# A change to a kernel

A Trainium2 kernel in raw Bass. Each change is traced through the code before it is run; then its result is given, and at the end why.

## The inputs

From the reference program:

~~~python
kernel_name = 'mk_seq_preln_d1_jaxref_r8_f9bb3d'
_drawn_inputs = setup_inputs
def setup_inputs(seed: int=0):
    np.random.seed(seed)
    _w = jnp.asarray
    def _L0_attn_setup():
        import jax, jax.numpy as jnp
        import numpy as np
        B, T, D, W = (2, 1024, 256, 128)
        PAD = -1.0
        key = jax.random.key(seed)
        k1, k2, k3 = jax.random.split(key, 3)
        x = jax.random.normal(k1, (B, T, D), jnp.float32)
        w_attn = jax.random.normal(k2, (3 * D, D), jnp.float32) * 0.02
        w_o = jax.random.normal(k3, (D, D), jnp.float32) * 0.02
        return {'x': x, 'w_attn': w_attn, 'w_o': w_o}
    _L0_attn_in = _L0_attn_setup()
    def _L0_ffn_setup():
        import jax, jax.numpy as jnp
        import numpy as np
        EPS = 1e-08
        def _quantize(w):
            gamma = jnp.mean(jnp.abs(w))
            return jnp.clip(jnp.round(w / (gamma + EPS)), -1.0, 1.0)
        def _bitlinear(x, w):
            return jnp.matmul(x, _quantize(w).T)
        key = jax.random.key(seed)
        k1, k2, k3, k4 = jax.random.split(key, 4)
        d, h = (256, 704)
        x = jax.random.normal(k1, (4, 256, d), dtype=jnp.float32)
        w1 = jax.random.normal(k2, (h, d), dtype=jnp.float32)
        w2 = jax.random.normal(k3, (h, d), dtype=jnp.float32)
        w3 = jax.random.normal(k4, (d, h), dtype=jnp.float32)
        return {'x': x, 'w1': w1, 'w2': w2, 'w3': w3}
    _L0_ffn_in = _L0_ffn_setup()
    _d = {'L0_attn_x': _L0_attn_in['x'], 'L0_attn_w_attn': _L0_attn_in['w_attn'], 'L0_attn_w_o': _L0_attn_in['w_o'], 'L0_ffn_w1': _L0_ffn_in['w1'], 'L0_ffn_w2': _L0_ffn_in['w2'], 'L0_ffn_w3': _L0_ffn_in['w3']}
    _x0 = _d['L0_attn_x']
    _d['L0_attn_x'] = jax.random.normal(jax.random.fold_in(jax.random.key(seed), 1), (8, 512, 256), dtype=_x0.dtype)
    del _x0
    return _d
def setup_inputs(seed=0):
    import zlib
    import numpy as np
    out = dict(_drawn_inputs(seed))
    spreads = {}
    factors = {'L0_attn_w_attn': 8.0, 'L0_attn_w_o': 8.0}
    for name, (base, spread) in spreads.items():
        noise = np.random.default_rng([zlib.crc32(name.encode()), seed]).standard_normal(out[name].shape)
        drawn = base * np.exp(spread * noise) if base else spread * noise
        out[name] = jnp.asarray(drawn.astype(out[name].dtype))
    for name, factor in factors.items():
        out[name] = (out[name] * factor).astype(out[name].dtype)
    return out
~~~

## The kernel

This version passes the check below. Parts that the changes do not touch are left out, as marked.

~~~python
from contextlib import ExitStack
import concourse.bass as bass
from concourse import mybir
P = 128
F32 = mybir.dt.float32
F32R = mybir.dt.float32r
BF16 = mybir.dt.bfloat16
ALU = mybir.AluOpType
ACT = mybir.ActivationFunctionType
AX_X = mybir.AxisListType.X
LN_EPS = 1e-5
QUANT_EPS = 1e-8
BIG = 3.4028234663852886e38
ZT, UV, SC, YA, XT, X2T = range(6)
A_USES = 12
FIRST_TURNS = {(0, XT): 0, (0, ZT): 2, (0, SC): 4, (0, UV): 6, (1, XT): 8, (0, YA): 10, (1, ZT): 12, (1, UV): 14,
               (0, X2T): 16}
FIRST_HIGHS = {(0, XT): 0, (0, ZT): 2, (0, UV): 4, (1, XT): 6, (1, ZT): 8, (1, UV): 10, (0, X2T): 12}
def turn_of(b, stage, last):
    if isinstance(b, int) and (b, stage) in FIRST_TURNS:
        return FIRST_TURNS[b, stage]
    if stage == XT:
        return b * A_USES - 2
    if stage == X2T:
        return b * A_USES + (10 if isinstance(b, int) and b == last else 12)
    return b * A_USES + 2 + 2 * stage
def highs_of(b, stage, last):
    if isinstance(b, int) and (b, stage) in FIRST_HIGHS:
# ... lines 29 to 34 left out
def build(nc, x, w_attn, w_o, w1, w2, w3, out):
    B, T, D = x.shape
    H = w1.shape[0]
    NB = T // P
    KD = D // P
    HC = H // P
    TAIL = H - HC * P
    assert NB == 4 and KD == 2 and TAIL == 64 and T == 512
    XB = NB * D
    NCH = 2 * HC + 1
    NU = HC + 1
    PS = 2
    WINDOW = float(P)
    x_dram = x.rearrange("b (j p) d -> p b j d", p=P)
    out_dram = out.rearrange("b (j p) d -> p b j d", p=P)
    with ExitStack() as ctx:
        def sb(name, shape, dt=F32):
            return ctx.enter_context(nc.sbuf_tensor(name, shape, dt))
        def bank(name):
            return ctx.enter_context(nc.psum_tensor(name, [P, 512], F32))
        def sem(name):
            return ctx.enter_context(nc.semaphore(name))
# ... lines 57 to 60 left out
        w12_n = sb("w12_n", [P, NCH, D])
        w3_n = sb("w3_n", [P, KD, H])
        m_hi, m_lo = sb("m_hi", [P, KD, D], F32R), sb("m_lo", [P, KD, D], F32R)
        wvo_hi, wvo_lo = sb("wvo_hi", [P, KD, D], F32R), sb("wvo_lo", [P, KD, D], F32R)
        above12, below12 = sb("above12", [P, NCH, D], BF16), sb("below12", [P, NCH, D], BF16)
        H3 = (HC + 1) * P
        above3, below3 = sb("above3", [P, KD, H3], BF16), sb("below3", [P, KD, H3], BF16)
        w12T = sb("w12T", [P, KD, NCH, P], F32R)
        w3T = sb("w3T", [P, HC + 1, D], F32R)
        abs_part = sb("abs_part", [P, 3 * PS])
        abs_total = sb("abs_total", [P, 3])
        thr, nthr = sb("thr", [P, 4]), sb("nthr", [P, 4])
        ident = sb("ident", [P, P])
        ident_bf, nident_bf = sb("ident_bf", [P, P], BF16), sb("nident_bf", [P, P], BF16)
        ones = sb("ones", [P, P])
# ... lines 76 to 79 left out
        mv1, mv2 = sb("mv1", [P, NB, 2]), sb("mv2", [P, NB, 2])
        veps1, veps2 = sb("veps1", [P, NB]), sb("veps2", [P, NB])
        rstd1, rstd2 = sb("rstd1", [P, NB]), sb("rstd2", [P, NB])
        xn1, xn2 = sb("xn1", [P, NB, D]), sb("xn2", [P, NB, D])
        xT_hi, xT_lo = sb("xT_hi", [P, KD, T], F32R), sb("xT_lo", [P, KD, T], F32R)
        x2T_hi, x2T_lo = sb("x2T_hi", [P, KD, T], F32R), sb("x2T_lo", [P, KD, T], F32R)
        z_hi, z_lo = sb("z_hi", [P, KD, T], F32R), sb("z_lo", [P, KD, T], F32R)
# ... lines 87 to 97 left out
        d_bank = [bank("d_bank0"), bank("d_bank1")]
        prep_bank = [up_bank[0][0], up_bank[0][1], up_bank[1][0], up_bank[1][1]]
        x_loaded = sem("x_loaded")
        wat_loaded, wo_loaded, wv_loaded = sem("wat_loaded"), sem("wo_loaded"), sem("wv_loaded")
        w1_loaded, w2_loaded, w3_loaded = sem("w1_loaded"), sem("w2_loaded"), sem("w3_loaded")
        zeroed, consts_ready, caps_ready = sem("zeroed"), sem("consts_ready"), sem("caps_ready")
        comp_full = sem("comp_full")
        comp_hi, comp_done = sem("comp_hi"), sem("comp_done")
        wo_turned = sem("wo_turned")
        part_zeroed, part_ready = sem("part_zeroed"), sem("part_ready")
        total_ready, thr_ready = sem("total_ready"), sem("thr_ready")
        ternary_ready, below3_ready = sem("ternary_ready"), sem("below3_ready")
        prep_full, prep_drained = sem("prep_full"), sem("prep_drained")
        stats1_done, mv1_ready, veps1_ready, rstd1_ready, xn1_ready = (
            sem("stats1_done"), sem("mv1_ready"), sem("veps1_ready"), sem("rstd1_ready"), sem("xn1_ready"))
        stats2_done, mv2_ready, veps2_ready, rstd2_ready, xn2_ready = (
            sem("stats2_done"), sem("mv2_ready"), sem("veps2_ready"), sem("rstd2_ready"), sem("xn2_ready"))
        a_full = sem("a_full")
        a_hi = sem("a_hi")
# ... lines 117 to 122 left out
        stored = sem("stored")
        waits_alone = sem("waits_alone")
        block = ctx.enter_context(nc.Block())
        def wait_alone(eng, what, count):
            eng.wait_ge(what, count)
            eng.sem_inc(waits_alone, 1)
        def low_of(n):
            if n < HC:
                return hid_lo[:, n, :], hid[:, n % 2, :], hid_hi[:, n, :]
            return tail_st[0:TAIL, :], hid[0:TAIL, n % 2, :], tail_hi[0:TAIL, :]
        def xblk(b, j, n=1):
            return xs[:, bass.ds(b * XB + j * D, n * D)]
        @block.sync
        def _(sp):
            sp.dma_start(xblk(0, 0, NB).rearrange("p (j d) -> p j d", j=NB), x_dram[:, 0]).then_inc(x_loaded, 16)
            sp.dma_start(w12_n[:, 0:HC, :], w1[0:HC * P, :].rearrange("(c p) d -> p c d", p=P)).then_inc(w1_loaded, 16)
            sp.dma_start(w12_n[TAIL:P, 2 * HC, :], w1[HC * P:H, :]).then_inc(w1_loaded, 16)
            sp.wait_ge(x_loaded, 16)
            sp.dma_start(xblk(1, 0, NB).rearrange("p (j d) -> p j d", j=NB), x_dram[:, 1]).then_inc(x_loaded, 16)
            sp.dma_start(w12_n[:, HC:2 * HC, :], w2[0:HC * P, :].rearrange("(c p) d -> p c d", p=P)).then_inc(w2_loaded, 16)
            sp.dma_start(w12_n[0:TAIL, 2 * HC, :], w2[HC * P:H, :]).then_inc(w2_loaded, 16)
            sp.dma_start(w3_n[:, :, :], w3.rearrange("(c p) h -> p c h", p=P)).then_inc(w3_loaded, 16)
            with sp.Fori(2, B) as i:
                sp.wait_ge(x_loaded, 16 * i)
                dst = xs[:, bass.ds(i * XB, XB)].rearrange("p (j d) -> p j d", j=NB)
                src = x_dram[:, bass.ds(i, 1)].rearrange("p o j d -> p (o j) d")
                sp.dma_start(dst, src).then_inc(x_loaded, 16)
            with sp.Fori(0, B) as i:
                sp.wait_ge(out_ready, 2 * i + 2)
                dst = out_dram[:, bass.ds(i, 1)].rearrange("p o j d -> p (o j) d")
                src = xs[:, bass.ds(i * XB, XB)].rearrange("p (j d) -> p j d", j=NB)
# ... lines 154 to 156 left out
        def _(pe):
            def a_take(b, stage, h, need=None):
                drained = turn_of(b, stage, B - 1) + h - 1
                if need is not None:
                    b0 = b if isinstance(b, int) else 3
                    if turn_of(b0, need, B - 1) + 2 > turn_of(b0, stage, B - 1) + h - 1:
                        drained = turn_of(b, need, B - 1) + 2
                if not (isinstance(drained, int) and drained <= 0):
                    pe.wait_ge(a_drained, drained)
                return a_bank[h]
            def turn(b, stage, xn, xn_ready):
                for k in range(KD):
                    bk = a_take(b, stage, k)
                    for j in range(NB):
                        if k == 0:
                            pe.wait_ge(xn_ready, b * NB + j + 1)
                        last = pe.transpose(bk[:, j * P:(j + 1) * P], xn[:, j, k * P:(k + 1) * P], ident[:, :])
                    last.then_inc(a_full, 1)
            def three(out_ap, terms):
                n = len(terms) * 3
                at = 0
                for lh, ll, rh, rl in terms:
                    for l, r in ((lh, rh), (lh, rl), (ll, rh)):
                        last = pe.matmul(out_ap, l, r, start=(at == 0), stop=(at == n - 1))
                        at += 1
                return last
            def z_products(b):
                for m in range(KD):
                    bk = a_take(b, ZT, m, need=XT)
                    ms = slice(m * P, (m + 1) * P)
                    three(bk[:, :], [(m_hi[:, k, ms], m_lo[:, k, ms], xT_hi[:, k, :], xT_lo[:, k, :])
                                     for k in range(KD)]).then_inc(a_full, 1)
            def u_products(b):
                for h in range(2):
                    bk = a_take(b, UV, h)
                    for j in (2 * h, 2 * h + 1):
                        js = slice(j * P, (j + 1) * P)
                        last = three(bk[:, (j % 2) * D:(j % 2 + 1) * D],
                                     [(xT_hi[:, k, js], xT_lo[:, k, js], wvo_hi[:, k, :], wvo_lo[:, k, :])
                                      for k in range(KD)])
                    last.then_inc(a_full, 1)
            def scores(b):
                for h, parts in enumerate(([(0, 0, 0), (1, P, 2 * P)], [(3, 2 * P, 0), (2, 2 * P, 2 * P)])):
                    bk = a_take(b, SC, h, need=ZT)
                    for j, q0, c0 in parts:
                        js, qs = slice(j * P, (j + 1) * P), slice(q0, q0 + 2 * P)
                        last = three(bk[:, c0:c0 + 2 * P],
                                     [(xT_hi[:, k, js], xT_lo[:, k, js], z_hi[:, k, qs], z_lo[:, k, qs])
                                      for k in range(KD)])
                    last.then_inc(a_full, 1)
            AT = {(0, 0): (0, 0), (0, 1): (0, P), (1, 1): (0, 2 * P), (1, 2): (0, 3 * P),
                  (3, 3): (1, P), (2, 2): (1, 2 * P), (2, 3): (1, 3 * P)}
            def attend(b):
                for h in range(2):
                    bk = a_take(b, YA, h, need=UV)
                    pe.wait_ge(at_lo_ready, b * 2 + h + 1)
                    for i in (2 * h, 2 * h + 1):
                        terms = []
                        for j in ([i - 1] if i else []) + [i]:
                            g, c = AT[(j, i)]
                            terms.append((at_hi[:, g, c:c + P], at_lo[:, g, c:c + P], u_hi[:, j, :], u_lo[:, j, :]))
                        last = three(bk[:, (i % 2) * D:(i % 2 + 1) * D], terms)
                    last.then_inc(a_full, 1)
# ... lines 220 to 248 left out
                                         skip_group_check=True)
                    if n == NU - 1 and j % 2 == 1:
                        last.then_inc(d_full, 1)
            def turn_ternary(fills):
                for n, blocks in fills:
                    if n >= 4:
                        pe.wait_ge(prep_drained, n - 3)
                    for q, (hi, lo) in enumerate(blocks):
                        o = prep_bank[n % 4][:, q * P:(q + 1) * P]
                        pe.matmul(o, hi, ident_bf[:, :], start=True, stop=False)
                        last = pe.matmul(o, lo, nident_bf[:, :], start=False, stop=True)
                    last.then_inc(prep_full, 1)
            def compose(bk, lhs, rhs):
                for k in range(KD):
                    for c in range(KD):
                        last = pe.matmul(bk[:, k * D:(k + 1) * D], lhs(c)[:, k * P:(k + 1) * P], rhs(c),
                                         start=(c == 0), stop=(c == KD - 1))
                last.then_inc(comp_full, 1)
            blocks = [(above12[:, c, k * P:(k + 1) * P], below12[:, c, k * P:(k + 1) * P])
                      for k in range(KD) for c in range(NCH)]
            fills12 = [(n, blocks[4 * n:4 * n + 4]) for n in range((len(blocks) + 3) // 4)]
            blocks = [(above3[:, k, c * P:(c + 1) * P], below3[:, k, c * P:(c + 1) * P])
                      for c in range(HC + 1) for k in range(KD)]
            fills3 = [(len(fills12) + n, blocks[4 * n:4 * n + 4]) for n in range(len(blocks) // 4)]
            pe.wait_ge(wat_loaded, 16)
            compose(d_bank[0], lambda c: wat[:, c, :], lambda c: wat[:, KD + c, :])
            pe.wait_ge(consts_ready, 1)
            turn(0, XT, xn1, xn1_ready)
            pe.wait_ge(wo_loaded, 16)
            for e in range(KD):
                for c in range(KD):
                    last = pe.transpose(d_bank[1][:, e * D + c * P:e * D + (c + 1) * P], wo_n[:, c, e * P:(e + 1) * P],
                                        ident[:, :])
            last.then_inc(comp_full, 1)
            pe.wait_ge(comp_done, 1)
            z_products(0)
            pe.wait_ge(wo_turned, 1)
            pe.wait_ge(wv_loaded, 16)
            compose(d_bank[0], lambda c: wat[:, 2 * KD + c, :], lambda c: woT[:, c, :])
            scores(0)
            pe.wait_ge(comp_done, 2)
            u_products(0)
            pe.wait_ge(part_ready, 6)
            pe.matmul(d_bank[1][:, 0:3 * PS], ones[:, :], abs_part[:, :], start=True, stop=True).then_inc(comp_full, 1)
            turn(1, XT, xn1, xn1_ready)
            attend(0)
            z_products(1)
            u_products(1)
            pe.wait_ge(consts_ready, 3)
            pe.wait_ge(ternary_ready, 4)
            turn_ternary(fills12[:2])
            pe.wait_ge(ternary_ready, 6)
            turn_ternary(fills12[2:4])
            turn(0, X2T, xn2, xn2_ready)
            turn_ternary(fills12[4:])
            pe.wait_ge(ternary_ready, 8)
            pe.wait_ge(below3_ready, 2)
            turn_ternary(fills3)
            pe.wait_ge(prep_drained, len(fills12) + len(fills3))
            def step(a, f, ahead, begun=False):
                if not begun:
                    z_products(a)
                up(f, 0)
                if not begun:
                    u_products(a)
                up(f, 1)
                up(f, 2)
                scores(a)
                up(f, 3)
                up(f, 4)
                attend(a)
                down(f, 0)
                up(f, 5)
                if ahead:
                    turn(a + 1, XT, xn1, xn1_ready)
# ... lines 324 to 345 left out
        def _(act):
            def high_pair(b, stage, dst, halves=range(2)):
                for h in halves:
                    act.wait_ge(a_full, turn_of(b, stage, B - 1) + h + 1)
                    act.activation(dst(h), a_bank[h][:, :], ACT.Copy).then_inc(a_hi, 1)
            def x_high(b):
                high_pair(b, XT, lambda k: xT_hi[:, k, :])
            def z_high(b):
                high_pair(b, ZT, lambda m: z_hi[:, m, :])
            def u_high(b, halves=range(2)):
                high_pair(b, UV, lambda h: u_hi[:, 2 * h:2 * h + 2, :].rearrange("p j d -> p (j d)"), halves)
            def x2_high(b):
                high_pair(b, X2T, lambda k: x2T_hi[:, k, :])
            def squares(b, h):
                cols = slice(0, 512) if h == 0 else slice(P, 512)
                act.wait_ge(a_drained, turn_of(b, SC, B - 1) + h + 1)
                if not (isinstance(b, int) and b == 0):
                    act.wait_ge(at_lo_ready, b * 2 + h - 1)
                act.activation(sc_sq[:, h, cols], sc_pos[:, h, cols], ACT.Square, scale=1.0 / WINDOW).then_inc(sq_ready, 1)
                act.activation(at_hi[:, h, cols], sc_pos[:, h, cols], ACT.Square, scale=1.0 / WINDOW).then_inc(at_hi_ready, 1)
# ... lines 366 to 374 left out
            def hid_high(b, n):
                act.wait_ge(hid_ready, b * NU + n + 1)
                if n < HC:
                    act.activation(hid_hi[:, n, :], hid[:, n % 2, :], ACT.Copy).then_inc(hid_hi_ready, 1)
                else:
                    act.activation(tail_hi[0:TAIL, :], hid[0:TAIL, n % 2, :], ACT.Copy).then_inc(hid_hi_ready, 1)
            def tail_stack(b):
                act.activation(tail_st[TAIL:P, :], hid[0:TAIL, HC % 2, :], ACT.Copy).then_inc(hid_hi_ready, 1)
            def drain_ternary(ns):
                for n in ns:
                    act.wait_ge(prep_full, n + 1)
                    nb12 = KD * NCH
                    if n < (nb12 + 3) // 4:
                        lo, hi = 4 * n, min(4 * n + 4, nb12)
                        dst = w12T[:, :, :, :].rearrange("p k c q -> p (k c q)")[:, lo * P:hi * P]
                    else:
                        lo = 4 * (n - (nb12 + 3) // 4)
                        hi = lo + 4
                        dst = w3T[:, :, :].rearrange("p c d -> p (c d)")[:, lo * P:hi * P]
                    act.activation(dst, prep_bank[n % 4][:, 0:(hi - lo) * P], ACT.Copy).then_inc(prep_drained, 1)
            def abs_sums(col, c0, rows):
                flat = w12_n[:, :, :].rearrange("p c d -> p (c d)")
                for at, c, n, rs in ((0, c0, HC, slice(0, P)), (1, 2 * HC, 1, rows)):
                    act.activation(above12[rs, c:c + n, :].rearrange("p c d -> p (c d)"), flat[rs, c * D:(c + n) * D], ACT.Abs,
                                   accum_out=abs_part[rs, col + at:col + at + 1]).then_inc(part_ready, 1)
            act.dma_start(wat[:, 0:2 * KD, :], w_attn[0:2 * D, :].rearrange("(c p) d -> p c d", p=P)).then_inc(wat_loaded, 16)
            act.dma_start(wo_n[:, :, :], w_o.rearrange("(c p) d -> p c d", p=P)).then_inc(wo_loaded, 16)
            act.dma_start(wat[:, 2 * KD:3 * KD, :], w_attn[2 * D:3 * D, :].rearrange("(c p) d -> p c d", p=P))\
               .then_inc(wv_loaded, 16)
            act.wait_ge(comp_full, 1)
            act.activation(m_hi[:, :, :].rearrange("p k d -> p (k d)"), d_bank[0][:, :], ACT.Copy).then_inc(comp_hi, 1)
            x_high(0)
            act.wait_ge(comp_full, 2)
            act.activation(woT[:, :, :].rearrange("p k d -> p (k d)"), d_bank[1][:, :], ACT.Copy).then_inc(wo_turned, 1)
            act.wait_ge(part_zeroed, 1)
            act.wait_ge(w1_loaded, 32)
            abs_sums(0, 0, slice(TAIL, P))
            z_high(0)
            act.wait_ge(comp_full, 3)
            act.activation(wvo_hi[:, :, :].rearrange("p k d -> p (k d)"), d_bank[0][:, :], ACT.Copy).then_inc(comp_hi, 1)
            squares(0, 0)
            squares(0, 1)
            act.wait_ge(w2_loaded, 32)
            abs_sums(PS, HC, slice(0, TAIL))
            u_high(0)
            act.wait_ge(w3_loaded, 16)
            for k in range(KD):
                act.activation(above3[:, k, 0:H], w3_n[:, k, :], ACT.Abs, accum_out=abs_part[:, 2 * PS + k:2 * PS + k + 1])\
                   .then_inc(part_ready, 1)
            x_high(1)
            z_high(1)
            u_high(1)
            drain_ternary(range(4))
            x2_high(0)
            drain_ternary(range(4, 9))
            def step(a, f, ahead, begun=False):
                if not begun:
                    z_high(a)
# ... lines 433 to 438 left out
                for n in (1, 2):
                    gates(f, n)
                    hid_high(f, n)
                squares(a, 0)
                squares(a, 1)
                for n in (3, 4):
                    gates(f, n)
# ... lines 446 to 466 left out
        def _(dve):
            def block_stats(b, stats, stats_done, blocks=range(NB)):
                for j in blocks:
                    dve.bn_stats(stats[:, j, :], xblk(b, j)).then_inc(stats_done, 1)
            def moments(b, stats, stats_done, mv, mv_ready, blocks=range(NB)):
                wait_alone(dve, stats_done, b * NB + blocks[-1] + 1)
                for j in blocks:
                    dve.bn_aggr(mv[:, j, :], stats[:, j, :]).then_inc(mv_ready, 1)
            def normalise(b, mv, rstd, rstd_ready, xn, xn_ready, blocks=range(NB)):
                pieces = NB // len(blocks)
                dve.wait_ge(rstd_ready, b * pieces + blocks[0] * pieces // NB + 1)
                for j in blocks:
                    dve.tensor_scalar(xn[:, j, :], xblk(b, j), mv[:, j, 0:1], rstd[:, j:j + 1],
                                      ALU.subtract, ALU.mult).then_inc(xn_ready, 1)
            def low(b, stage, h, hi, dst):
                dve.wait_ge(a_hi, highs_of(b, stage, B - 1) + h + 1)
                dve.tensor_tensor(dst, a_bank[h][:, :], hi.bitcast(F32), ALU.subtract).then_inc(a_drained, 1)
            def x_low(b):
                for k in range(KD):
                    low(b, XT, k, xT_hi[:, k, :], xT_lo[:, k, :])
            def z_low(b):
                for m in range(KD):
                    low(b, ZT, m, z_hi[:, m, :], z_lo[:, m, :])
            def u_low(b):
                for h in range(2):
                    hs = slice(2 * h, 2 * h + 2)
                    low(b, UV, h, u_hi[:, hs, :].rearrange("p j d -> p (j d)"),
                        u_lo[:, hs, :].rearrange("p j d -> p (j d)"))
            def x2_low(b):
                for k in range(KD):
                    low(b, X2T, k, x2T_hi[:, k, :], x2T_lo[:, k, :])
            def mask(b, h):
                dve.wait_ge(a_full, turn_of(b, SC, B - 1) + h + 1)
                if not (isinstance(b, int) and b == 0):
                    dve.wait_ge(at_hi_ready, b * 2 + h - 1)
                cap = cap01[:, :, :, :].rearrange("p a c q -> p (a c q)") if h == 0 else \
                    cap23[:, :, :].rearrange("p a q -> p (a q)")
                cols = slice(0, 512) if h == 0 else slice(P, 512)
                dve.scalar_tensor_tensor(out=sc_pos[:, h, cols], in0=a_bank[h][:, cols], scalar=0.0, in1=cap,
                                         op0=ALU.max, op1=ALU.min).then_inc(a_drained, 1)
            def add_attention(b):
                for h in range(2):
                    dve.wait_ge(a_full, turn_of(b, YA, B - 1) + h + 1)
                    dve.tensor_tensor(xblk(b, 2 * h, 2), a_bank[h][:, :], xblk(b, 2 * h, 2), ALU.add).then_inc(a_drained, 1)
                    if h == 1:
                        moments(b, stats2, stats2_done, mv2, mv2_ready, (0, 1))
                    wait_alone(dve, a_drained, turn_of(b, YA, B - 1) + h + 1)
                    block_stats(b, stats2, stats2_done, (2 * h, 2 * h + 1))
                moments(b, stats2, stats2_done, mv2, mv2_ready, (2, 3))
            def hidden(b, n):
                dve.wait_ge(gate_ready, b * NU + n + 1)
                if not (isinstance(b, int) and b == 0 and n < 2):
                    dve.wait_ge(hid_lo_ready, b * NU + n - 1)
                if n == HC % 2 and not (isinstance(b, int) and b == 0):
                    dve.wait_ge(hid_hi_ready, b * (NU + 1))
                rows = slice(0, P) if n < HC else slice(0, TAIL)
                dve.tensor_tensor(hid[rows, n % 2, :], up_bank[n % 2][1 if n < HC else 0][rows, :], gate[rows, n % 2, :],
                                  ALU.mult).then_inc(hid_ready, 1)
# ... lines 525 to 534 left out
            dve.tensor_tensor(m_lo[:, :, :].rearrange("p k d -> p (k d)"), d_bank[0][:, :],
                              m_hi[:, :, :].rearrange("p k d -> p (k d)").bitcast(F32), ALU.subtract).then_inc(comp_done, 1)
            x_low(0)
            dve.wait_ge(x_loaded, 32)
            block_stats(1, stats1, stats1_done)
            moments(1, stats1, stats1_done, mv1, mv1_ready)
            z_low(0)
            normalise(1, mv1, rstd1, rstd1_ready, xn1, xn1_ready)
            dve.wait_ge(comp_hi, 2)
            dve.tensor_tensor(wvo_lo[:, :, :].rearrange("p k d -> p (k d)"), d_bank[0][:, :],
                              wvo_hi[:, :, :].rearrange("p k d -> p (k d)").bitcast(F32), ALU.subtract).then_inc(comp_done, 1)
            dve.wait_ge(caps_ready, 4)
            mask(0, 0)
            mask(0, 1)
            u_low(0)
            dve.wait_ge(comp_full, 4)
            dve.tensor_reduce(abs_total[:, :], d_bank[1][:, 0:3 * PS].rearrange("p (w c) -> p w c", w=3), AX_X,
                              ALU.add).then_inc(total_ready, 1)
            dve.wait_ge(total_ready, 1)
            half_mean, half_eps = 0.5 / (H * D), 0.5 * QUANT_EPS
            for t, sign in ((thr, 1.0), (nthr, -1.0)):
                dve.tensor_scalar(t[:, 0:3], abs_total[:, :], sign * half_mean, sign * half_eps, ALU.mult, ALU.add)\
                   .then_inc(thr_ready, 1)
                for rows, c in ((slice(TAIL, P), 0), (slice(0, TAIL), 1)):
                    dve.tensor_scalar(t[rows, 3:4], abs_total[rows, c:c + 1], sign * half_mean, sign * half_eps,
                                      ALU.mult, ALU.add).then_inc(thr_ready, 1)
            dve.wait_ge(thr_ready, 6)
            def ternary(above, below, src, c):
                dve.tensor_scalar(above, src, thr[:, c:c + 1], None, ALU.is_gt).then_inc(ternary_ready, 1)
                if below is not None:
                    dve.tensor_scalar(below, src, nthr[:, c:c + 1], None, ALU.is_lt).then_inc(ternary_ready, 1)
            ternary(above12[:, 0:HC, :], below12[:, 0:HC, :], w12_n[:, 0:HC, :], 0)
            x_low(1)
            add_attention(0)
            ternary(above12[:, HC:2 * HC, :], below12[:, HC:2 * HC, :], w12_n[:, HC:2 * HC, :], 1)
            z_low(1)
            normalise(0, mv2, rstd2, rstd2_ready, xn2, xn2_ready, (0, 1))
            normalise(0, mv2, rstd2, rstd2_ready, xn2, xn2_ready, (2, 3))
            ternary(above12[:, 2 * HC, :], below12[:, 2 * HC, :], w12_n[:, 2 * HC, :], 3)
            u_low(1)
            x2_low(0)
            ternary(above3[:, :, 0:H], None, w3_n[:, :, :], 2)
            ternary(above3[:, :, H:H3], None, w3_n[:, :, HC * P:H], 2)
            def step(a, f, ahead, begun=False):
                if not begun:
                    z_low(a)
                hidden(f, 0)
                if ahead:
                    wait_alone(dve, x_loaded, 16 * a + 32)
                    block_stats(a + 1, stats1, stats1_done)
                    moments(a + 1, stats1, stats1_done, mv1, mv1_ready)
# ... lines 586 to 593 left out
                hidden(f, 3)
                hidden(f, 4)
                add_attention(a)
                normalise(a, mv2, rstd2, rstd2_ready, xn2, xn2_ready, (0, 1))
                hidden(f, 5)
                normalise(a, mv2, rstd2, rstd2_ready, xn2, xn2_ready, (2, 3))
                if ahead:
                    x_low(a + 1)
                x2_low(a)
# ... lines 603 to 616 left out
        def _(pool):
# ... lines 618 to 625 left out
            def inv_std2(b):
                for piece in range(2):
                    inv_std(b * 2 + piece, mv2, mv2_ready, veps2, veps2_ready, rstd2, rstd2_ready, 2, piece)
# ... lines 629 to 650 left out
            before = dict(compare_op=ALU.is_ge, fill=0.0, base=0, channel_multiplier=1)
            pool.affine_select(out=cap01[:, :, 0, :], in_=cap01[:, :, 0, :], pattern=[[0, 2], [1, P]], **same).then_inc(caps_ready, 1)
            pool.affine_select(out=cap01[:, :, 1, :], in_=cap01[:, :, 1, :], pattern=[[0, 2], [-1, P]], **before).then_inc(caps_ready, 1)
            pool.affine_select(out=cap23[:, 0:2, :], in_=cap23[:, 0:2, :], pattern=[[0, 2], [1, P]], **same).then_inc(caps_ready, 1)
            pool.affine_select(out=cap23[:, 2, :], in_=cap23[:, 2, :], pattern=[[-1, P]], **before).then_inc(caps_ready, 1)
            pool.wait_ge(consts_ready, 1)
            pool.tensor_copy(ident_bf[:, :], ident[:, :]).then_inc(consts_ready, 1)
            pool.tensor_scalar(nident_bf[:, :], ident[:, :], -1.0, None, ALU.mult).then_inc(consts_ready, 1)
            inv_std1(1)
            at_low(0)
            pool.wait_ge(w3_loaded, 16)
            pool.wait_ge(thr_ready, 6)
            pool.tensor_scalar(below3[:, :, H:H3], w3_n[:, :, HC * P:H], nthr[:, 2:3], None, ALU.is_lt)\
                .then_inc(below3_ready, 1)
            inv_std2(0)
            pool.tensor_scalar(below3[:, :, 0:H], w3_n[:, :, :], nthr[:, 2:3], None, ALU.is_lt).then_inc(below3_ready, 1)
            def step(a, f, ahead):
                hid_low(f, 0)
# ... lines 669 to 683 left out
_INS = ['L0_attn_x', 'L0_attn_w_attn', 'L0_attn_w_o', 'L0_ffn_w1', 'L0_ffn_w2', 'L0_ffn_w3']
def kernel(**inputs):
# ... lines 686 to 691 left out
    for name in _INS:
        a = _np.ascontiguousarray(inputs[name])
        arrays[f"in_{name}_dram"] = a
        args.append(nc.dram_tensor(f"in_{name}_dram", a.shape, _mybir.dt.from_np(a.dtype), kind="ExternalInput").ap())
    shape = inputs['L0_attn_x'].shape
    args.append(nc.dram_tensor("out_0_dram", shape, _mybir.dt.float32, kind="ExternalOutput").ap())
# ... lines 698 to 701 left out
~~~

## The check

Each version is built for the chip and then run in the instruction-level simulator with its race detector on. The run must end, and the outputs must be finite and agree with the reference within bounds. A version can fail by a data race, a semaphore race, a deadlock, NaN or inf, wrong values, a read of memory that it has not written, or a refusal by the build. The simulator fills memory that was never written with NaN and refuses most reads of bytes that still belong to an earlier tile.

## Change 1, to the kernel above

~~~diff
--- before.py
+++ after.py
@@ -13,7 +13,7 @@
 BIG = 3.4028234663852886e38
 ZT, UV, SC, YA, XT, X2T = range(6)
 A_USES = 12
-FIRST_TURNS = {(0, XT): 0, (0, ZT): 2, (0, SC): 4, (0, UV): 6, (1, XT): 8, (0, YA): 10, (1, ZT): 12, (1, UV): 14,
+FIRST_TURNS = {(0, XT): 0, (0, ZT): 2, (0, UV): 4, (1, XT): 6, (0, SC): 8, (1, ZT): 10, (0, YA): 12, (1, UV): 14,
                (0, X2T): 16}
 FIRST_HIGHS = {(0, XT): 0, (0, ZT): 2, (0, UV): 4, (1, XT): 6, (1, ZT): 8, (1, UV): 10, (0, X2T): 12}
 def turn_of(b, stage, last):
@@ -107,6 +107,7 @@
         part_zeroed, part_ready = sem("part_zeroed"), sem("part_ready")
         total_ready, thr_ready = sem("total_ready"), sem("thr_ready")
         ternary_ready, below3_ready = sem("ternary_ready"), sem("below3_ready")
+        tails_ready = sem("tails_ready")
         prep_full, prep_drained = sem("prep_full"), sem("prep_drained")
         stats1_done, mv1_ready, veps1_ready, rstd1_ready, xn1_ready = (
             sem("stats1_done"), sem("mv1_ready"), sem("veps1_ready"), sem("rstd1_ready"), sem("xn1_ready"))
@@ -126,6 +127,23 @@
         def wait_alone(eng, what, count):
             eng.wait_ge(what, count)
             eng.sem_inc(waits_alone, 1)
+        nb12 = KD * NCH
+        FILLS12 = [(0, 4), (NCH + 1, NCH + HC)] + [(4, 8), (8, 12)] + [(NCH + HC, NCH + HC + 4), (NCH + HC + 4, nb12)]
+        N_FILLS = len(FILLS12) + KD * (HC + 1) // 4
+        def fill_range(n):
+            lo = 4 * (n - len(FILLS12))
+            return FILLS12[n] if n < len(FILLS12) else (lo, lo + 4)
+        def prep_bank_of(n):
+            return prep_bank[n % 4] if n < len(FILLS12) else d_bank[(n - len(FILLS12)) % 2]
+        def ternary_blocks(n):
+            lo, hi = fill_range(n)
+            if n < len(FILLS12):
+                return [(above12[:, c, k * P:(k + 1) * P], below12[:, c, k * P:(k + 1) * P])
+                        for k, c in (divmod(i, NCH) for i in range(lo, hi))]
+            return [(above3[:, k, c * P:(c + 1) * P], below3[:, k, c * P:(c + 1) * P])
+                    for c, k in (divmod(i, KD) for i in range(lo, hi))]
+        def xT_of(b):
+            return (x2T_hi, x2T_lo) if isinstance(b, int) and b == 0 else (xT_hi, xT_lo)
         def low_of(n):
             if n < HC:
                 return hid_lo[:, n, :], hid[:, n % 2, :], hid_hi[:, n, :]
@@ -135,9 +153,9 @@
         @block.sync
         def _(sp):
             sp.dma_start(xblk(0, 0, NB).rearrange("p (j d) -> p j d", j=NB), x_dram[:, 0]).then_inc(x_loaded, 16)
+            sp.wait_ge(x_loaded, 16)
             sp.dma_start(w12_n[:, 0:HC, :], w1[0:HC * P, :].rearrange("(c p) d -> p c d", p=P)).then_inc(w1_loaded, 16)
             sp.dma_start(w12_n[TAIL:P, 2 * HC, :], w1[HC * P:H, :]).then_inc(w1_loaded, 16)
-            sp.wait_ge(x_loaded, 16)
             sp.dma_start(xblk(1, 0, NB).rearrange("p (j d) -> p j d", j=NB), x_dram[:, 1]).then_inc(x_loaded, 16)
             sp.dma_start(w12_n[:, HC:2 * HC, :], w2[0:HC * P, :].rearrange("(c p) d -> p c d", p=P)).then_inc(w2_loaded, 16)
             sp.dma_start(w12_n[0:TAIL, 2 * HC, :], w2[HC * P:H, :]).then_inc(w2_loaded, 16)
@@ -181,27 +199,30 @@
                         at += 1
                 return last
             def z_products(b):
+                x_hi, x_lo = xT_of(b)
                 for m in range(KD):
                     bk = a_take(b, ZT, m, need=XT)
                     ms = slice(m * P, (m + 1) * P)
-                    three(bk[:, :], [(m_hi[:, k, ms], m_lo[:, k, ms], xT_hi[:, k, :], xT_lo[:, k, :])
+                    three(bk[:, :], [(m_hi[:, k, ms], m_lo[:, k, ms], x_hi[:, k, :], x_lo[:, k, :])
                                      for k in range(KD)]).then_inc(a_full, 1)
             def u_products(b):
+                x_hi, x_lo = xT_of(b)
                 for h in range(2):
                     bk = a_take(b, UV, h)
                     for j in (2 * h, 2 * h + 1):
                         js = slice(j * P, (j + 1) * P)
                         last = three(bk[:, (j % 2) * D:(j % 2 + 1) * D],
-                                     [(xT_hi[:, k, js], xT_lo[:, k, js], wvo_hi[:, k, :], wvo_lo[:, k, :])
+                                     [(x_hi[:, k, js], x_lo[:, k, js], wvo_hi[:, k, :], wvo_lo[:, k, :])
                                       for k in range(KD)])
                     last.then_inc(a_full, 1)
             def scores(b):
+                x_hi, x_lo = xT_of(b)
                 for h, parts in enumerate(([(0, 0, 0), (1, P, 2 * P)], [(3, 2 * P, 0), (2, 2 * P, 2 * P)])):
                     bk = a_take(b, SC, h, need=ZT)
                     for j, q0, c0 in parts:
                         js, qs = slice(j * P, (j + 1) * P), slice(q0, q0 + 2 * P)
                         last = three(bk[:, c0:c0 + 2 * P],
-                                     [(xT_hi[:, k, js], xT_lo[:, k, js], z_hi[:, k, qs], z_lo[:, k, qs])
+                                     [(x_hi[:, k, js], x_lo[:, k, js], z_hi[:, k, qs], z_lo[:, k, qs])
                                       for k in range(KD)])
                     last.then_inc(a_full, 1)
             AT = {(0, 0): (0, 0), (0, 1): (0, P), (1, 1): (0, 2 * P), (1, 2): (0, 3 * P),
@@ -249,12 +270,12 @@
                                          skip_group_check=True)
                     if n == NU - 1 and j % 2 == 1:
                         last.then_inc(d_full, 1)
-            def turn_ternary(fills):
-                for n, blocks in fills:
+            def turn_ternary(ns):
+                for n in ns:
                     if n >= 4:
-                        pe.wait_ge(prep_drained, n - 3)
-                    for q, (hi, lo) in enumerate(blocks):
-                        o = prep_bank[n % 4][:, q * P:(q + 1) * P]
+                        pe.wait_ge(prep_drained, n - 3 if n < len(FILLS12) + 2 else n - 1)
+                    for q, (hi, lo) in enumerate(ternary_blocks(n)):
+                        o = prep_bank_of(n)[:, q * P:(q + 1) * P]
                         pe.matmul(o, hi, ident_bf[:, :], start=True, stop=False)
                         last = pe.matmul(o, lo, nident_bf[:, :], start=False, stop=True)
                     last.then_inc(prep_full, 1)
@@ -264,47 +285,43 @@
                         last = pe.matmul(bk[:, k * D:(k + 1) * D], lhs(c)[:, k * P:(k + 1) * P], rhs(c),
                                          start=(c == 0), stop=(c == KD - 1))
                 last.then_inc(comp_full, 1)
-            blocks = [(above12[:, c, k * P:(k + 1) * P], below12[:, c, k * P:(k + 1) * P])
-                      for k in range(KD) for c in range(NCH)]
-            fills12 = [(n, blocks[4 * n:4 * n + 4]) for n in range((len(blocks) + 3) // 4)]
-            blocks = [(above3[:, k, c * P:(c + 1) * P], below3[:, k, c * P:(c + 1) * P])
-                      for c in range(HC + 1) for k in range(KD)]
-            fills3 = [(len(fills12) + n, blocks[4 * n:4 * n + 4]) for n in range(len(blocks) // 4)]
+            def abs_sum(c0, c1):
+                pe.matmul(d_bank[1][:, c0:c1], ones[:, :], abs_part[:, c0:c1], start=True, stop=True).then_inc(comp_full, 1)
             pe.wait_ge(wat_loaded, 16)
             compose(d_bank[0], lambda c: wat[:, c, :], lambda c: wat[:, KD + c, :])
             pe.wait_ge(consts_ready, 1)
-            turn(0, XT, xn1, xn1_ready)
             pe.wait_ge(wo_loaded, 16)
             for e in range(KD):
                 for c in range(KD):
                     last = pe.transpose(d_bank[1][:, e * D + c * P:e * D + (c + 1) * P], wo_n[:, c, e * P:(e + 1) * P],
                                         ident[:, :])
             last.then_inc(comp_full, 1)
-            pe.wait_ge(comp_done, 1)
-            z_products(0)
+            turn(0, XT, xn1, xn1_ready)
             pe.wait_ge(wo_turned, 1)
             pe.wait_ge(wv_loaded, 16)
+            pe.wait_ge(comp_done, 1)
             compose(d_bank[0], lambda c: wat[:, 2 * KD + c, :], lambda c: woT[:, c, :])
-            scores(0)
+            z_products(0)
             pe.wait_ge(comp_done, 2)
             u_products(0)
+            turn(1, XT, xn1, xn1_ready)
+            scores(0)
+            pe.wait_ge(part_ready, 4)
+            abs_sum(0, 2 * PS)
+            z_products(1)
+            attend(0)
             pe.wait_ge(part_ready, 6)
-            pe.matmul(d_bank[1][:, 0:3 * PS], ones[:, :], abs_part[:, :], start=True, stop=True).then_inc(comp_full, 1)
-            turn(1, XT, xn1, xn1_ready)
-            attend(0)
-            z_products(1)
+            pe.wait_ge(total_ready, 1)
+            abs_sum(2 * PS, 3 * PS)
             u_products(1)
             pe.wait_ge(consts_ready, 3)
+            pe.wait_ge(ternary_ready, 2)
+            turn_ternary((0, 1))
+            turn(0, X2T, xn2, xn2_ready)
             pe.wait_ge(ternary_ready, 4)
-            turn_ternary(fills12[:2])
-            pe.wait_ge(ternary_ready, 6)
-            turn_ternary(fills12[2:4])
-            turn(0, X2T, xn2, xn2_ready)
-            turn_ternary(fills12[4:])
-            pe.wait_ge(ternary_ready, 8)
-            pe.wait_ge(below3_ready, 2)
-            turn_ternary(fills3)
-            pe.wait_ge(prep_drained, len(fills12) + len(fills3))
+            pe.wait_ge(tails_ready, 2)
+            turn_ternary(range(2, len(FILLS12)))
+            pe.wait_ge(prep_drained, len(FILLS12))
             def step(a, f, ahead, begun=False):
                 if not begun:
                     z_products(a)
@@ -312,11 +329,17 @@
                 if not begun:
                     u_products(a)
                 up(f, 1)
+                if begun:
+                    pe.wait_ge(ternary_ready, 6)
+                    pe.wait_ge(below3_ready, 2)
+                    turn_ternary(range(len(FILLS12), N_FILLS))
                 up(f, 2)
                 scores(a)
                 up(f, 3)
                 up(f, 4)
                 attend(a)
+                if begun:
+                    pe.wait_ge(prep_drained, N_FILLS)
                 down(f, 0)
                 up(f, 5)
                 if ahead:
@@ -349,7 +372,7 @@
                     act.wait_ge(a_full, turn_of(b, stage, B - 1) + h + 1)
                     act.activation(dst(h), a_bank[h][:, :], ACT.Copy).then_inc(a_hi, 1)
             def x_high(b):
-                high_pair(b, XT, lambda k: xT_hi[:, k, :])
+                high_pair(b, XT, lambda k: xT_of(b)[0][:, k, :])
             def z_high(b):
                 high_pair(b, ZT, lambda m: z_hi[:, m, :])
             def u_high(b, halves=range(2)):
@@ -383,15 +406,11 @@
             def drain_ternary(ns):
                 for n in ns:
                     act.wait_ge(prep_full, n + 1)
-                    nb12 = KD * NCH
-                    if n < (nb12 + 3) // 4:
-                        lo, hi = 4 * n, min(4 * n + 4, nb12)
-                        dst = w12T[:, :, :, :].rearrange("p k c q -> p (k c q)")[:, lo * P:hi * P]
-                    else:
-                        lo = 4 * (n - (nb12 + 3) // 4)
-                        hi = lo + 4
-                        dst = w3T[:, :, :].rearrange("p c d -> p (c d)")[:, lo * P:hi * P]
-                    act.activation(dst, prep_bank[n % 4][:, 0:(hi - lo) * P], ACT.Copy).then_inc(prep_drained, 1)
+                    lo, hi = fill_range(n)
+                    dst = w12T[:, :, :, :].rearrange("p k c q -> p (k c q)") if n < len(FILLS12) else \
+                        w3T[:, :, :].rearrange("p c d -> p (c d)")
+                    act.activation(dst[:, lo * P:hi * P], prep_bank_of(n)[:, 0:(hi - lo) * P], ACT.Copy)\
+                       .then_inc(prep_drained, 1)
             def abs_sums(col, c0, rows):
                 flat = w12_n[:, :, :].rearrange("p c d -> p (c d)")
                 for at, c, n, rs in ((0, c0, HC, slice(0, P)), (1, 2 * HC, 1, rows)):
@@ -403,30 +422,30 @@
                .then_inc(wv_loaded, 16)
             act.wait_ge(comp_full, 1)
             act.activation(m_hi[:, :, :].rearrange("p k d -> p (k d)"), d_bank[0][:, :], ACT.Copy).then_inc(comp_hi, 1)
-            x_high(0)
             act.wait_ge(comp_full, 2)
             act.activation(woT[:, :, :].rearrange("p k d -> p (k d)"), d_bank[1][:, :], ACT.Copy).then_inc(wo_turned, 1)
+            x_high(0)
             act.wait_ge(part_zeroed, 1)
             act.wait_ge(w1_loaded, 32)
             abs_sums(0, 0, slice(TAIL, P))
-            z_high(0)
             act.wait_ge(comp_full, 3)
             act.activation(wvo_hi[:, :, :].rearrange("p k d -> p (k d)"), d_bank[0][:, :], ACT.Copy).then_inc(comp_hi, 1)
+            z_high(0)
+            u_high(0)
+            x_high(1)
+            act.wait_ge(w2_loaded, 32)
+            abs_sums(PS, HC, slice(0, TAIL))
             squares(0, 0)
             squares(0, 1)
-            act.wait_ge(w2_loaded, 32)
-            abs_sums(PS, HC, slice(0, TAIL))
-            u_high(0)
+            z_high(1)
             act.wait_ge(w3_loaded, 16)
             for k in range(KD):
                 act.activation(above3[:, k, 0:H], w3_n[:, k, :], ACT.Abs, accum_out=abs_part[:, 2 * PS + k:2 * PS + k + 1])\
                    .then_inc(part_ready, 1)
-            x_high(1)
-            z_high(1)
             u_high(1)
-            drain_ternary(range(4))
+            drain_ternary((0, 1))
             x2_high(0)
-            drain_ternary(range(4, 9))
+            drain_ternary(range(2, len(FILLS12)))
             def step(a, f, ahead, begun=False):
                 if not begun:
                     z_high(a)
@@ -439,6 +458,8 @@
                 for n in (1, 2):
                     gates(f, n)
                     hid_high(f, n)
+                    if begun and n == 1:
+                        drain_ternary(range(len(FILLS12), N_FILLS))
                 squares(a, 0)
                 squares(a, 1)
                 for n in (3, 4):
@@ -472,8 +493,7 @@
                 wait_alone(dve, stats_done, b * NB + blocks[-1] + 1)
                 for j in blocks:
                     dve.bn_aggr(mv[:, j, :], stats[:, j, :]).then_inc(mv_ready, 1)
-            def normalise(b, mv, rstd, rstd_ready, xn, xn_ready, blocks=range(NB)):
-                pieces = NB // len(blocks)
+            def normalise(b, mv, rstd, rstd_ready, xn, xn_ready, blocks=range(NB), pieces=1):
                 dve.wait_ge(rstd_ready, b * pieces + blocks[0] * pieces // NB + 1)
                 for j in blocks:
                     dve.tensor_scalar(xn[:, j, :], xblk(b, j), mv[:, j, 0:1], rstd[:, j:j + 1],
@@ -483,9 +503,9 @@
                 dve.tensor_tensor(dst, a_bank[h][:, :], hi.bitcast(F32), ALU.subtract).then_inc(a_drained, 1)
             def x_low(b):
                 for k in range(KD):
-                    low(b, XT, k, xT_hi[:, k, :], xT_lo[:, k, :])
-            def z_low(b):
-                for m in range(KD):
+                    low(b, XT, k, xT_of(b)[0][:, k, :], xT_of(b)[1][:, k, :])
+            def z_low(b, chunks=range(KD)):
+                for m in chunks:
                     low(b, ZT, m, z_hi[:, m, :], z_lo[:, m, :])
             def u_low(b):
                 for h in range(2):
@@ -538,43 +558,50 @@
             dve.wait_ge(x_loaded, 32)
             block_stats(1, stats1, stats1_done)
             moments(1, stats1, stats1_done, mv1, mv1_ready)
-            z_low(0)
-            normalise(1, mv1, rstd1, rstd1_ready, xn1, xn1_ready)
             dve.wait_ge(comp_hi, 2)
             dve.tensor_tensor(wvo_lo[:, :, :].rearrange("p k d -> p (k d)"), d_bank[0][:, :],
                               wvo_hi[:, :, :].rearrange("p k d -> p (k d)").bitcast(F32), ALU.subtract).then_inc(comp_done, 1)
+            z_low(0, (0,))
+            normalise(1, mv1, rstd1, rstd1_ready, xn1, xn1_ready, (0, 1))
+            z_low(0, (1,))
+            normalise(1, mv1, rstd1, rstd1_ready, xn1, xn1_ready, (2, 3))
+            u_low(0)
+            x_low(1)
             dve.wait_ge(caps_ready, 4)
             mask(0, 0)
             mask(0, 1)
-            u_low(0)
-            dve.wait_ge(comp_full, 4)
-            dve.tensor_reduce(abs_total[:, :], d_bank[1][:, 0:3 * PS].rearrange("p (w c) -> p w c", w=3), AX_X,
-                              ALU.add).then_inc(total_ready, 1)
-            dve.wait_ge(total_ready, 1)
-            half_mean, half_eps = 0.5 / (H * D), 0.5 * QUANT_EPS
-            for t, sign in ((thr, 1.0), (nthr, -1.0)):
-                dve.tensor_scalar(t[:, 0:3], abs_total[:, :], sign * half_mean, sign * half_eps, ALU.mult, ALU.add)\
-                   .then_inc(thr_ready, 1)
-                for rows, c in ((slice(TAIL, P), 0), (slice(0, TAIL), 1)):
-                    dve.tensor_scalar(t[rows, 3:4], abs_total[rows, c:c + 1], sign * half_mean, sign * half_eps,
-                                      ALU.mult, ALU.add).then_inc(thr_ready, 1)
+            def thresholds(w0, w1, count):
+                dve.wait_ge(comp_full, 3 + count)
+                dve.tensor_reduce(abs_total[:, w0:w1], d_bank[1][:, w0 * PS:w1 * PS].rearrange("p (w c) -> p w c", c=PS), AX_X,
+                                  ALU.add).then_inc(total_ready, 1)
+                dve.wait_ge(total_ready, count)
+                half_mean, half_eps = 0.5 / (H * D), 0.5 * QUANT_EPS
+                for t, sign in ((thr, 1.0), (nthr, -1.0)):
+                    dve.tensor_scalar(t[:, w0:w1], abs_total[:, w0:w1], sign * half_mean, sign * half_eps, ALU.mult, ALU.add)\
+                       .then_inc(thr_ready, 1)
+                    if w0 == 0:
+                        for rows, c in ((slice(TAIL, P), 0), (slice(0, TAIL), 1)):
+                            dve.tensor_scalar(t[rows, 3:4], abs_total[rows, c:c + 1], sign * half_mean, sign * half_eps,
+                                              ALU.mult, ALU.add).then_inc(thr_ready, 1)
+            def compare(out, src, t, c, op):
+                dve.tensor_scalar(out, src, t[:, c:c + 1], None, op).then_inc(ternary_ready, 1)
+            thresholds(0, 2, 1)
             dve.wait_ge(thr_ready, 6)
-            def ternary(above, below, src, c):
-                dve.tensor_scalar(above, src, thr[:, c:c + 1], None, ALU.is_gt).then_inc(ternary_ready, 1)
-                if below is not None:
-                    dve.tensor_scalar(below, src, nthr[:, c:c + 1], None, ALU.is_lt).then_inc(ternary_ready, 1)
-            ternary(above12[:, 0:HC, :], below12[:, 0:HC, :], w12_n[:, 0:HC, :], 0)
-            x_low(1)
+            compare(above12[:, 0:HC, :], w12_n[:, 0:HC, :], thr, 0, ALU.is_gt)
+            z_low(1, (0,))
+            compare(below12[:, 0:HC, :], w12_n[:, 0:HC, :], nthr, 0, ALU.is_lt)
+            z_low(1, (1,))
             add_attention(0)
-            ternary(above12[:, HC:2 * HC, :], below12[:, HC:2 * HC, :], w12_n[:, HC:2 * HC, :], 1)
-            z_low(1)
-            normalise(0, mv2, rstd2, rstd2_ready, xn2, xn2_ready, (0, 1))
-            normalise(0, mv2, rstd2, rstd2_ready, xn2, xn2_ready, (2, 3))
-            ternary(above12[:, 2 * HC, :], below12[:, 2 * HC, :], w12_n[:, 2 * HC, :], 3)
+            thresholds(2, 3, 2)
+            compare(above12[:, HC:2 * HC, :], w12_n[:, HC:2 * HC, :], thr, 1, ALU.is_gt)
+            normalise(0, mv2, rstd2, rstd2_ready, xn2, xn2_ready, (0, 1), 2)
+            normalise(0, mv2, rstd2, rstd2_ready, xn2, xn2_ready, (2, 3), 2)
             u_low(1)
+            compare(below12[:, HC:2 * HC, :], w12_n[:, HC:2 * HC, :], nthr, 1, ALU.is_lt)
             x2_low(0)
-            ternary(above3[:, :, 0:H], None, w3_n[:, :, :], 2)
-            ternary(above3[:, :, H:H3], None, w3_n[:, :, HC * P:H], 2)
+            dve.wait_ge(thr_ready, 8)
+            compare(above3[:, :, 0:H], w3_n[:, :, :], thr, 2, ALU.is_gt)
+            compare(above3[:, :, H:H3], w3_n[:, :, HC * P:H], thr, 2, ALU.is_gt)
             def step(a, f, ahead, begun=False):
                 if not begun:
                     z_low(a)
@@ -594,9 +621,9 @@
                 hidden(f, 3)
                 hidden(f, 4)
                 add_attention(a)
-                normalise(a, mv2, rstd2, rstd2_ready, xn2, xn2_ready, (0, 1))
+                normalise(a, mv2, rstd2, rstd2_ready, xn2, xn2_ready, (0, 1), 2)
                 hidden(f, 5)
-                normalise(a, mv2, rstd2, rstd2_ready, xn2, xn2_ready, (2, 3))
+                normalise(a, mv2, rstd2, rstd2_ready, xn2, xn2_ready, (2, 3), 2)
                 if ahead:
                     x_low(a + 1)
                 x2_low(a)
@@ -658,11 +685,14 @@
             pool.tensor_scalar(nident_bf[:, :], ident[:, :], -1.0, None, ALU.mult).then_inc(consts_ready, 1)
             inv_std1(1)
             at_low(0)
+            pool.wait_ge(thr_ready, 6)
+            for t, out, op in ((thr, above12, ALU.is_gt), (nthr, below12, ALU.is_lt)):
+                pool.tensor_scalar(out[:, 2 * HC, :], w12_n[:, 2 * HC, :], t[:, 3:4], None, op).then_inc(tails_ready, 1)
+            inv_std2(0)
             pool.wait_ge(w3_loaded, 16)
-            pool.wait_ge(thr_ready, 6)
+            pool.wait_ge(thr_ready, 8)
             pool.tensor_scalar(below3[:, :, H:H3], w3_n[:, :, HC * P:H], nthr[:, 2:3], None, ALU.is_lt)\
                 .then_inc(below3_ready, 1)
-            inv_std2(0)
             pool.tensor_scalar(below3[:, :, 0:H], w3_n[:, :, :], nthr[:, 2:3], None, ALU.is_lt).then_inc(below3_ready, 1)
             def step(a, f, ahead):
                 hid_low(f, 0)
~~~

### Trace

1. The hunks in order.
 - `FIRST_TURNS` becomes XT0 0, ZT0 2, UV0 4, XT1 6, SC0 8, ZT1 10, YA0 12, UV1 14, X2T0 16. `FIRST_HIGHS` is kept.
 - `tails_ready` is a new semaphore.
 - `FILLS12`, `N_FILLS`, `fill_range`, `prep_bank_of`, `ternary_blocks` and `xT_of` are new. Batch 0 keeps x^T in `x2T_*`, and w3 fills use `d_bank`.
 - Sync waits on `x_loaded` before the w1 loads.
 - PE: products use `xT_of`; the prologue is reordered; the absolute sum is split; w3 fills move into the begun step.
 - ACT: drains and prologue are reordered, and the w3 drain sits after `hid_high(f, 1)`.
 - DVE: `normalise` takes `pieces`, `z_low` takes `chunks`, thresholds are computed in two parts, and tail comparisons leave.
 - Pool: it writes the tails of `above12` and `below12`, and `inv_std2(0)` moves earlier.

2. Does the `a_bank` order match on all engines? PE issues XT0, ZT0, UV0, XT1, SC0, ZT1, YA0, UV1, X2T0, which is the table, two `a_full` each. DVE drains by `x_low(0)`, two `z_low(0)`, `u_low(0)`, `x_low(1)`, two masks, two `z_low(1)`, `add_attention(0)`, `u_low(1)`, `x2_low(0)`: the same order. SC1 by formula is 12+2+4 = 18, following X2T0's 16 and 17. ACT's copies run XT0, ZT0, UV0, XT1, ZT1, UV1, X2T0, which gives 0, 2, 4, 6, 8, 10, 12 as in `FIRST_HIGHS`. All three agree.

3. `a_take` values. z(0): drained 2 and 2, so both x_low pieces are written. u(0): 3, 4. XT1: 5, 6. Scores(0): 7, 8, past z_low's 4. z(1): 9, 10, past x_low(1)'s 8. attend(0): 11, 12, past u_low's 6. u(1): 13, 14. X2T0: 15, 16. Each bank's previous user is drained and each low operand is written.

4. Can batch 0's x^T in `x2T_hi/lo` be overwritten early? Its PE readers are z(0), u(0) and scores(0). `x2_high(0)` waits `a_full` 17, incremented by a PE transpose issued after all of them. The Trainium skill's TensorE page states that matmuls complete in program order. `x2_low(0)` follows through `a_hi`. Symbolic batches and batch 1 select `xT_*`, and `x_high(1)` touches nothing batch 0 reads. The sharing is ordered.

5. Is `xn1` overwritten under `turn(0, XT)`? `normalise(1, ..., (0, 1))` follows `z_low(0, (0,))`, which needs `a_hi` 3, hence `a_full` 3, hence the first z product, which PE issues after both transposes. With pieces 1, both calls wait `rstd1_ready` 1+0+1 = 2; (2,3) gives 2*1//4 = 0, also 2. The attention calls pass 2: batch 0 waits 1 then 2. The default calls formerly derived 4//4 = 1, now the default 1.

6. `d_bank` in the prologue. `comp_full` is 1 for m, 2 for wo, 3 for wvo, 4 and 5 for the two sums. Compose 2 waits `wo_turned` 1 and `comp_done` 1, so bank 0 has been read by `m_hi` and `m_lo`. DVE's `wvo_lo` waits `comp_hi` 2, keeping it off ACT's read. The first sum writes bank 1 columns 0:4 after `wo_turned`. DVE reads it at `comp_full` 3+1 = 4. The second sum writes columns 4:6 only after `total_ready` 1, so it cannot collide with that reduction; it is read at 5. Rearranging 0:4 with c=2 gives w=2, and 4:6 gives w=1, matching `abs_total[:, 0:2]` and `[:, 2:3]`.

7. Are the sums complete when read? ACT's part increments are 2 for w1, 2 for w2, 2 for w3. PE waits 4 before columns 0:4 and 6 before columns 4:6. `thr_ready` reaches 2*(1+2) = 6, then 8. DVE waits 6 before the w1/w2 comparisons and 8 before w3; Pool waits 6 before column 3 and 8 before column 2. DVE's late write to column 2 misses the bytes Pool reads in column 3.

8. Moved tail comparisons. Pool writes `above12[:, 2 * HC, :]` and `below12[:, 2 * HC, :]`, all in SBUF, so Pool may access them. ACT used that `above12` region as Abs scratch, and w1/w2 loads fill `w12_n`. ACT waits 32 on each load, then `part_ready`, PE, `comp_full`, DVE, `thr_ready` 6 leads to Pool. PE waits `tails_ready` 2. Bytes and readers are covered.

9. Do the fills cover every block? NCH = 11, HC = 5, nb12 = 22. Ranges are (0,4), (12,16), (4,8), (8,12), (16,20), (20,22): exactly 0 to 21 once. Fills 0 and 1 are k=0 c 0..3 and k=1 c 1..4, all w1, so `ternary_ready` 2 suffices. The rest needs w2 (`ternary_ready` 4) and tails. Source and destination use the same range. Fill 4 reuses prep bank 0 after drained 1, and fill 5 bank 1 after 2. `prep_drained` 6 precedes `up(f, 0)`, which needs `w12T`.

10. w3 fills: N_FILLS = 6 + 12//4 = 9. Fills 6, 7, 8 use banks d0, d1, d0. Fill 8 waits 8-1 = 7, meaning fill 6 is drained. For fills 6 and 7, d0's last reader was covered by `comp_done` 2; d1's last reader, the second reduction, precedes the DVE comparison giving `ternary_ready` 6, and DVE waited `total_ready` 2. Ranges (0,4), (4,8), (8,12) fit `w3T`'s 12 blocks. `down(f, 0)` comes after `prep_drained` 9, so no stale `w3T` or bank clash is reached.

11. Deadlock in the prologue? DVE after masks waits `comp_full` 4; PE issues it after scores(0) once ACT has made `part_ready` 4, before squares. Then `z_low(1)` needs z(1), which waits only for the masks. attend(0) needs `at_lo_ready`, from Pool's `at_low(0)`, placed before its threshold wait. `add_attention(0)` needs attend, not the second sum. The second sum needs `part_ready` 6, which ACT gives after `z_high(1)`. Pool's `inv_std2(0)` precedes its wait for 8, so the normalisation is not held. No cycle appears.

12. Deadlock in the begun step? PE fill 8 waits ACT's drain of 6, behind `hid_high(f, 1)`, which needs gate and hidden 1, fed by `up(f, 1)`, already issued. Fills wait for comparisons completed before DVE's and Pool's steps. A cycle would need a hidden DVE wait on scores before `hidden(f, 1)`; lines 586 to 593 are left out, and the printed ACT order, `hid_high` 1 and 2 then squares, suggests otherwise but does not prove it.

13. Sync's early wait is met by the preceding DMA. `w1_loaded` and `w2_loaded` are still waited at their full 32. Space changes by no tensor, and one semaphore is added.

14. No fault is found. The riskiest new access is the w3 fill in `d_bank`, closed by `pe.wait_ge(prep_drained, N_FILLS)` and the n-1 wait; next is the x^T sharing, closed by `a_full` 17. The residual risk is the left-out middle of the begun step. The forecast is a pass.

Verdict before the run: it passes the check (chance of passing: 87 in 100).

### Result

The version passed the check.

## Why change 1 passed

A near version failed with a data race:

~~~text
RaceCondition: Single-core race (core 0)
WRITE(xT_hi) without proper synchronization with prior op READ(xT_hi) which is PE instruction #69, but this WRITE is only synchronized with PE instructions through #64.
Prior Instruction I-197 :  PE Matmult out=[dt.float32@a_bank0_set:[[512, 128], [1, 256]]] in=[dt.float32r@z_lo_set+512:[[1024, 128], [1, 256]], dt.float32r@xT_hi_set+512:[[1024, 128], [1, 128]]] start_tensor_calc=False stop_tensor_calc=False tile_size=(128, 128) tile_position=(0, 0) 
[cut]
~~~

From that version to this one:

~~~diff
--- before.py
+++ after.py
@@ -143,4 +143,6 @@
             return [(above3[:, k, c * P:(c + 1) * P], below3[:, k, c * P:(c + 1) * P])
                     for c, k in (divmod(i, KD) for i in range(lo, hi))]
+        def xT_of(b):
+            return (x2T_hi, x2T_lo) if isinstance(b, int) and b == 0 else (xT_hi, xT_lo)
         def low_of(n):
             if n < HC:
@@ -198,10 +200,12 @@
                 return last
             def z_products(b):
+                x_hi, x_lo = xT_of(b)
                 for m in range(KD):
                     bk = a_take(b, ZT, m, need=XT)
                     ms = slice(m * P, (m + 1) * P)
-                    three(bk[:, :], [(m_hi[:, k, ms], m_lo[:, k, ms], xT_hi[:, k, :], xT_lo[:, k, :])
+                    three(bk[:, :], [(m_hi[:, k, ms], m_lo[:, k, ms], x_hi[:, k, :], x_lo[:, k, :])
                                      for k in range(KD)]).then_inc(a_full, 1)
             def u_products(b):
+                x_hi, x_lo = xT_of(b)
                 for h in range(2):
                     bk = a_take(b, UV, h)
@@ -209,8 +213,9 @@
                         js = slice(j * P, (j + 1) * P)
                         last = three(bk[:, (j % 2) * D:(j % 2 + 1) * D],
-                                     [(xT_hi[:, k, js], xT_lo[:, k, js], wvo_hi[:, k, :], wvo_lo[:, k, :])
+                                     [(x_hi[:, k, js], x_lo[:, k, js], wvo_hi[:, k, :], wvo_lo[:, k, :])
                                       for k in range(KD)])
                     last.then_inc(a_full, 1)
             def scores(b):
+                x_hi, x_lo = xT_of(b)
                 for h, parts in enumerate(([(0, 0, 0), (1, P, 2 * P)], [(3, 2 * P, 0), (2, 2 * P, 2 * P)])):
                     bk = a_take(b, SC, h, need=ZT)
@@ -218,5 +223,5 @@
                         js, qs = slice(j * P, (j + 1) * P), slice(q0, q0 + 2 * P)
                         last = three(bk[:, c0:c0 + 2 * P],
-                                     [(xT_hi[:, k, js], xT_lo[:, k, js], z_hi[:, k, qs], z_lo[:, k, qs])
+                                     [(x_hi[:, k, js], x_lo[:, k, js], z_hi[:, k, qs], z_lo[:, k, qs])
                                       for k in range(KD)])
                     last.then_inc(a_full, 1)
@@ -368,5 +373,5 @@
                     act.activation(dst(h), a_bank[h][:, :], ACT.Copy).then_inc(a_hi, 1)
             def x_high(b):
-                high_pair(b, XT, lambda k: xT_hi[:, k, :])
+                high_pair(b, XT, lambda k: xT_of(b)[0][:, k, :])
             def z_high(b):
                 high_pair(b, ZT, lambda m: z_hi[:, m, :])
@@ -499,5 +504,5 @@
             def x_low(b):
                 for k in range(KD):
-                    low(b, XT, k, xT_hi[:, k, :], xT_lo[:, k, :])
+                    low(b, XT, k, xT_of(b)[0][:, k, :], xT_of(b)[1][:, k, :])
             def z_low(b, chunks=range(KD)):
                 for m in chunks:
~~~

The easiest place to break is the new issue order. `turn(1, XT, xn1, xn1_ready)` now stands before `scores(0)`, while `scores(0)` still reads batch 0's x^T. `x_high(1)` waits for `a_full` 6+0+1 = 7, which the batch 1 transposes raise, so nothing makes it wait for the scores.

The near version kept both batches in `xT_hi`. Its message names a PE matmul that reads `xT_hi_set+512` and `z_lo_set+512` into `a_bank0`. That fits the `(0, 0, 0)` part of `scores(0)` at k = 1: the output has no column offset, and 512 is the start of the second k chunk in both operands. The unnamed write is likely `x_high(1)`. `xT_lo` was exposed in the same way through `x_low(1)` (not run).

Here `xT_of(0)` gives `x2T_hi, x2T_lo` to the writers and to all three product functions, so batch 1's write touches other bytes. The next writer of `x2T_hi` waits for `a_full` 17, raised after `scores(0)` on PE, whose matmuls complete in program order by a skill page.

The kernel before the change was protected by order: `turn(1, XT, ...)` came after `scores(0)` and `u_products(0)`, and `x_high(1)` waited for `a_full` 9. The deciding rule, from the message, is that an engine's overwrite must be synchronised with every earlier read of the same bytes by another engine.

On a chip. No chip run of this version is shown, and a pass in the simulator leaves that open.

The trace in hindsight. The forecast was right. Step 4 decided it: it lists z(0), u(0) and scores(0) as readers of `x2T_*`, closes the reuse with `a_full` 17, and notes that `x_high(1)` "touches nothing batch 0 reads". Step 14 ranked the w3 fills in `d_bank` above this sharing; the near run shows that the sharing is what the new order needs.

The recount agrees: takes of 2 and 2 up to 15 and 16, `thr_ready` 6 then 8, 22 blocks over six fills, nine fills in all.

Step 12 rests on left-out DVE lines, as it says. Step 11 also leans on the left-out body of `at_low`, and step 10 on that of `down`. The pass settles the deadlock doubt in the begun step for the simulator only.

When a reordering puts the next batch's producer ahead of the current batch's last reader, compare the semaphore count that the overwrite waits for with the count that the last reader raises; if it is lower and nothing else orders the overwrite after that reader, the two batches need a later wait, the old order or separate buffers, and a borrowed buffer's next writer needs the same check.
